# A change to a kernel

A Trainium2 kernel in raw Bass. Each change is traced through the code before it is run; then its result is given, and at the end why.

## The inputs

From the reference program:

~~~python
kernel_name = 'mk_decoder_preln_d1_seqx_r8_6e700e'
~~~

The reference program's inputs, by name, type and shape:

~~~text
x: float32 [2, 512, 128]
ctx_768: float32 [2, 77, 96]
L0_attn_W_qkv: float32 [384, 128]
L0_attn_W_o: float32 [128, 128]
L0_xattn_Wq: float32 [128, 128]
L0_xattn_bq: float32 [128]
L0_xattn_Wk: float32 [96, 128]
L0_xattn_bk: float32 [128]
L0_xattn_Wv: float32 [96, 128]
L0_xattn_bv: float32 [128]
L0_xattn_W1: float32 [128, 256]
L0_xattn_b1: float32 [256]
L0_xattn_W2: float32 [256, 128]
L0_xattn_b2: float32 [128]
L0_ffn_gate_w: float32 [128, 8]
L0_ffn_w1: float32 [8, 128, 512]
L0_ffn_w2: float32 [8, 512, 128]
~~~

## The kernel

This version passes the check below. Parts that the changes do not touch are left out, as marked.

~~~python
from contextlib import ExitStack
import numpy as np
import concourse.bass as bass
from concourse import mybir
F32 = mybir.dt.float32
BF16 = mybir.dt.bfloat16
F32R = mybir.dt.float32r
ALU = mybir.AluOpType
ACT = mybir.ActivationFunctionType
AX = mybir.AxisListType
P = 128
B, S, C, H = 2, 512, 128, 16
HD = C // H
NT = S // P
M, CT = 77, 96
MP = 80
E, CAP, FF = 8, 2 * S // 8, 512
NC = FF // P
G = 4
NG = H // G
SCALE = float(np.float32(HD ** -0.5))
EPS = 1e-5
PARTS = 3
SLOT_ROWS = PARTS * PARTS * HD
ALIBI = SLOT_ROWS
MAXROW = 96
ROWS = MAXROW + 2
VW = 32
def max_units(kind):
    if kind == "cross":
        return [(t, tuple(range(G)), M) for t in range(NT)]
    return ([(3, (h,), 4 * P) for h in range(G)] + [(2, (h,), 3 * P) for h in range(G)]
            + [(1, (0, 1), 2 * P), (1, (2, 3), 2 * P), (0, (0, 1, 2, 3), P)])
def exp_units(kind):
    if kind == "cross":
        return [(S * h, S, [(h, 0, 0, 0)]) for h in range(G)]
    units = []
    for a in (0, 2):
        for h in (a, a + 1):
            units.append((2 * S * h, S, [(h, 0, 0, 0)]))
            units.append((2 * S * h + S, S, [(h, 1, 0, 1), (h, 3, 3 * P, 3)]))
        units.append((2 * S * G + S * (a // 2), S, [(a, 2, 0, 2), (a + 1, 2, 2 * P, 2)]))
    return units
WEIGHT = {"score_slot": 0.85, "cross_slot": 0.85, "max": 0.6, "negmax": 1.0, "values": 0.9, "values_out": 0.6,
# ... lines 45 to 48 left out
VALUE_SLOTS = (2, 3, 5, 6, 7, 8, 9)
NEGROW_DELAY = 3
LEAD_UNITS = 6
def together(streams, requires, bank_users):
    clocks, places, order, done = [0.0] * len(streams), [0] * len(streams), [], {}
    holder = None
    while True:
        choice = None
        for i, stream in enumerate(streams):
            if places[i] == len(stream):
                continue
            entry = stream[places[i]][1]
            needs = requires.get(entry, [])
            if any(need not in done for need in needs):
                continue
            if holder and holder[0] != i and entry and entry[0] in bank_users["all"]:
                continue
            at = max([clocks[i]] + [done[need] for need in needs])
            if choice is None or at < choice[0]:
                choice = (at, i)
        if choice is None:
            break
        at, i = choice
        weight, entry = streams[i][places[i]]
        places[i] += 1
        clocks[i] = at + weight
        if entry:
            order.append(entry)
            done[entry] = clocks[i]
            if holder and holder[0] == i and entry[0] == holder[1]:
                holder = None
            if entry[0] in bank_users["held"]:
                holder = (i, bank_users["held"][entry[0]])
    assert all(p == len(stream) for p, stream in zip(places, streams))
    return order
def schedule():
    def weigh(*entries):
        return [(WEIGHT[entry[0]], entry) for entry in entries]
    def maxima(n):
        return weigh(*[("max", n, i) for i in range(len(max_units(KIND(n))))])
    def finish(n):
        return weigh(*[("values", n, j) for j in range(NT if KIND(n) == "self" else 1)], ("values_out", n)) \
            + [(WEIGHT["pause"], None)] + weigh(("output", n))
    def step(n, ahead=(), lead=0):
        entries = []
        add = entries.append
        slot = WEIGHT["score_slot" if KIND(n) == "self" else "cross_slot"]
        exp = [("scores", n, i) for i in range(len(exp_units(KIND(n))))]
        mx = [("max", m, i) for m in ahead for i in range(len(max_units(KIND(m))))][lead:]
        n_slots = max(len(exp), len(mx))
        chunks = [entry for _, entry in finish(n - 1)] if n not in FIRST else []
        for i in range(n_slots):
            if i < len(exp):
                add((slot, exp[i]))
            for _ in range(-(-len(mx) // (n_slots - i))):
                add((0 if i < len(exp) else slot, mx.pop(0)))
                m, last = entries[-1][1][1:]
                if last == len(max_units(KIND(m))) - 1:
                    add((0, ("negmax", m)))
                    pending.append([m, NEGROW_DELAY if KIND(n) == "self" else 1])
            if pending:
                pending[0][1] -= 1
                if pending[0][1] < 0:
                    add((0, ("negrow", pending.pop(0)[0])))
            if chunks and (i in VALUE_SLOTS if n_slots > 6 else i >= 1):
                add((0, chunks.pop(0)))
        entries.extend((slot / 2, c) for c in chunks)
        return entries
    def tail(b):
        return weigh(("onT", b), ("residual", b), ("sum", b), ("norm", b), ("xnT", 1, b), ("q2", b), ("q2parts", b),
                     ("q2read", b))
    def mlp(b):
        return weigh(("onT", B + b), ("hidden", b, 0), ("hidden", b, 1), ("mlp", b), ("sum", B + b),
                     ("norm", B + b), ("xnT", 2, b), ("gate", b), ("probs", b), ("choice", b))
    def selection(b):
        return weigh(*[("top", b, r) for r in range(ROUNDS)], ("slots", b), ("slotsT", b))
    def experts(b):
        first, last = b * E, (b + 1) * E
        entries = [("choose", first), ("gather", first), ("turn", first), ("choose", first + 1)]
        for k in range(first, last):
            entries.append(("experts_hidden", k))
            if k + 1 < last:
                entries.append(("gather", k + 1))
            if k + 2 < last:
                entries.append(("choose", k + 2))
            entries.append(("experts_out", k))
            if k > first:
                entries.append(("combine", k - 1))
            if k + 1 < last:
                entries.append(("turn", k + 1))
        entries += [("combine", last - 1), ("combined", b)]
        return [(WEIGHT["expert"], entry) for entry in entries]
    def beginning(n):
        return maxima(n) + weigh(("negmax", n)) + [(0, ("negrow", n))]
    pending = []
    attention = maxima(0) + weigh(("negmax", 0)) + maxima(1)[0:LEAD_UNITS]
    attention.insert(3 - LEAD_UNITS, (0, ("negrow", 0)))
    attention += step(0, [1, 2], LEAD_UNITS) + weigh(("context_keys",))
    for n in range(1, 2 * NG - 2):
        attention += step(n, [n + 2])
    attention += step(6) + step(7, [8, 9]) + step(8, [10]) + step(9, [11]) + step(10) + step(11) + finish(11)
    attention += beginning(12) + beginning(13) + step(12, [14]) + step(13, [15]) + step(14) + step(15) + finish(15)
    chains = [tail(b) + mlp(b) + selection(b) + weigh(("finish", b)) for b in range(B)]
    requires = {("onT", 0): [("output", 3)], ("onT", 1): [("output", 7)], ("max", 8, 0): [("q2read", 0)],
                ("max", 12, 0): [("q2read", 1)], ("onT", 2): [("output", 11), ("q2parts", 1)],
                ("onT", 3): [("output", 15), ("choice", 0)], ("weights", 0): [("output", 7)],
                ("choose", 0): [("slotsT", 0)], ("choose", E): [("slotsT", 1)],
                ("finish", 0): [("combined", 0)], ("finish", 1): [("combined", 1)],
                ("experts_hidden", 0): [("weights", 3)]}
    bank_users = {"held": {"residual": "sum", "mlp": "sum", "q2": "q2parts"},
                  "all": ("onT", "residual", "xnT", "q2", "hidden", "mlp", "gate", "choice", "slotsT", "finish")}
    return together([attention + experts(0) + experts(1)] + chains + [weigh(*[("weights", i) for i in range(4)])],
                    requires, bank_users)
GROUPS = [("self", b, g) for b in range(B) for g in range(NG)] + [("cross", b, g) for b in range(B) for g in range(NG)]
NGR = len(GROUPS)
ROUNDS = CAP // 8
FIRST = (0, 12)
def KIND(n):
    return GROUPS[n][0]
MX_FIRST, ST_FIRST = [0], [0]
for _kind, _, _ in GROUPS:
    MX_FIRST.append(MX_FIRST[-1] + len(max_units(_kind)))
    ST_FIRST.append(ST_FIRST[-1] + len(exp_units(_kind)))
def play(handlers):
    for what, *args in schedule():
        if what in handlers:
            handlers[what](*args)
def split(engine, link, parts, value, rest):
    link(engine.tensor_copy(parts[:, 0], value))
    link(engine.tensor_tensor(rest, value, parts[:, 0], ALU.subtract))
    link(engine.tensor_copy(parts[:, 1], rest))
    return engine.tensor_tensor(parts[:, 2], rest, parts[:, 1], ALU.subtract)
def decoder_block(nc, x, first, ctxw, late, rows, k_fixed, q_fixed, k2_fixed, mw1, mw2, out):
    MXB, STB = 3, 2
    ctx = ExitStack()
    with ctx:
        def sb(name, shape, dt=F32):
            return ctx.enter_context(nc.sbuf_tensor(name, shape, dt))
        def sem(name):
            return ctx.enter_context(nc.semaphore(name))
        def cut(tile, *widths):
            at, res = 0, []
            for w in widths:
                res.append(tile[:, at:at + w])
                at += w
            return res
        ps = [ctx.enter_context(nc.psum_tensor(f"bank{i}", [P, 512], F32)) for i in range(8)]
        mx_banks = [ps[2], ps[3], ps[7]]
        st_banks = [ps[4], ps[5]]
        pv_bank, tp_bank, tail_bank = ps[0], ps[1], ps[6]
        gather_banks, hid_banks, turn_bank, y_bank, comb_bank = [ps[2], ps[3]], [ps[5], ps[1]], ps[4], ps[7], ps[0]
        x_sb = sb("x_sb", [P, B, NT, C])
        xn = sb("xn", [P, B, NT, C])
        xnT = sb("xnT", [P, B, S])
        stats = sb("stats", [P, NT, 6])
        mv = sb("mv", [P, B * NT, 2])
# ... lines 205 to 211 left out
        late_sb = sb("late_sb", [P, 7 * C + 4 + E])
        woT_sb, wq_sb, w1_sb, w2_sb, iota_sb, b1_sb, bq_sb, bk_sb, gw_sb = cut(late_sb, C, C, 2 * C, 2 * C, C, 2, 1, 1, E)
        rows_sb = sb("rows_sb", [P, 2 * C])
        bv_sb, b2_sb = rows_sb[0:M, 0:C], rows_sb[:, C:2 * C]
# ... lines 216 to 225 left out
        V2s = sb("V2s", [M, B, H, VW])
        prob = [sb(f"prob{i}", [P, 5 * 2 * S]) for i in range(2)]
        nmax = [sb(f"nmax{i}", [P, NT, G]) for i in range(2)]
        nmp = [sb(f"nmp{i}", [P, NT, 2, G], BF16) for i in range(2)]
# ... lines 230 to 232 left out
        on = [sb(f"on{b}", [P, NT, C]) for b in range(B)]
        onT = [sb(f"onT{b}", [P, S]) for b in range(B)]
        mw1_sb = Ks[0][:].rearrange("p h s -> p (h s)").bitcast(F32).rearrange("p (e f) -> p e f", e=E)
        mw2_sb = Ks[1][:].rearrange("p h s -> p (h s)").bitcast(F32).rearrange("p (e c n) -> p e c n", e=E, c=NC)
        q32 = [Qs[b][:].rearrange("p h s -> p (h s)").bitcast(F32) for b in range(B)]
        h1 = [q32[b][:, 0:2 * S].rearrange("p (j s) -> p j s", j=2) for b in range(B)]
        work, sel, slot = ([q32[b][0:E, i * S:(i + 1) * S] for b in range(B)] for i in (2, 3, 4))
        ones = sb("ones", [E, S])
        top8 = sb("top8", [E, 8])
        gmax = sb("gmax", [P, NT])
        gsum = sb("gsum", [P, NT])
        pr = [sb(f"pr{b}", [P, NT, E]) for b in range(B)]
        pr_rest = sb("pr_rest", [P, NT, E])
        prs = [sb(f"prs{b}", [P, PARTS, NT, E], BF16) for b in range(B)]
        xns = [sb(f"xns{b}", [P, PARTS, NT, C], BF16) for b in range(B)]
        onehot = [sb(f"onehot{i}", [P, NT, CAP], BF16) for i in range(2)]
        scatter = [sb(f"scatter{i}", [P, S], F32R) for i in range(2)]
        ys = [sb(f"ys{i}", [P, 2, C], F32R) for i in range(2)]
        slT = [sb(f"slT{b}", [P, NT, E]) for b in range(B)]
        pslot = [sb(f"pslot{i}", [P, 1]) for i in range(2)]
        combT = [oT[b] for b in range(B)]
        hidden = [prob[0][:, i * S:(i + 1) * S] for i in range(2)]
        xin = [prob[1][:, i * CAP:(i + 1) * CAP] for i in range(2)]
        q_scr = [nc.dram_tensor(f"q_scr{i}", (PARTS, HD * H, S), BF16, kind="Internal").ap() for i in range(2 * B)]
        k_scr = [nc.dram_tensor(f"k_scr{b}", (PARTS, HD * H, S), BF16, kind="Internal").ap() for b in range(B)]
        k2_scr = nc.dram_tensor("k2_scr", (PARTS, HD * H, B * MP), BF16, kind="Internal").ap()
        s_x = [sem(f"s_x{b}") for b in range(B)]
        s_first = sem("s_first")
        s_ctxw = sem("s_ctxw")
        s_late = sem("s_late")
        s_moew = sem("s_moew")
        s_const = sem("s_const")
        s_fixed = [sem(f"s_fixed{b}") for b in range(B)]
        s_fixed2 = sem("s_fixed2")
        s_vpad = sem("s_vpad")
        s_dve = sem("s_dve")
        s_pool = sem("s_pool")
        s_identb = sem("s_identb")
        s_var = sem("s_var")
        s_rstd = sem("s_rstd")
        s_xn = sem("s_xn")
        s_centred = sem("s_centred")
# ... lines 275 to 321 left out
        s_slT = sem("s_slT")
        s_onehot = sem("s_onehot")
        s_gather = sem("s_gather")
        s_xin = sem("s_xin")
        s_pslot = sem("s_pslot")
        s_turn = sem("s_turn")
        s_scatter = sem("s_scatter")
        s_hid = sem("s_hid")
        s_gelu = sem("s_gelu")
        s_yp = sem("s_yp")
        s_yhi = sem("s_yhi")
        s_y = sem("s_y")
# ... lines 334 to 341 left out
        def _(sp):
            ROWS_OF_PART = PARTS * HD
            HALF = H // 2
            def write_q(i):
                sp.wait_ge(s_qparts, i + 1)
                sp.dma_start(q_scr[i].rearrange("p c s -> c p s"), qparts[i % 2][:]).then_inc(s_qscr, 16)
            def read_q(i, b):
                sp.wait_ge(s_qscr, 16 * (i + 1))
                if i >= B:
                    sp.wait_ge(s_st, ST_FIRST[NG * (b + 1)])
                for half in range(2):
                    for p in range(PARTS):
                        src = q_scr[i][p].rearrange("(d h) s -> d h s", d=HD)[:, HALF * half:HALF * (half + 1)]
                        src = src.rearrange("d h s -> d (h s)").unsqueeze(0).to_broadcast([PARTS, HD, HALF * S])
                        dst = Qs[b][ROWS_OF_PART * p:ROWS_OF_PART * (p + 1), HALF * half:HALF * (half + 1)]
                        sp.dma_start(dst.rearrange("p h s -> p (h s)"), src).then_inc(s_qstack[i][half], 16)
            def write_k(i, scr, width):
                sp.wait_ge(s_kparts[i], 1)
                sp.dma_start(scr.rearrange("p c s -> c p s"), kparts[i % 2][:, :, 0:width]).then_inc(s_kscr, 16)
            def read_k(i, tile, scr):
                sp.wait_ge(s_kscr, 16 * (i + 1))
                src = scr.rearrange("p (d h) s -> (p d) h s", d=HD)
                for half in range(2):
                    heads = slice(HALF * half, HALF * (half + 1))
                    for r in range(PARTS):
                        sp.dma_start(tile[ROWS_OF_PART * r:ROWS_OF_PART * (r + 1), heads], src[:, heads])\
                            .then_inc(s_kstack[i][half], 16)
# ... lines 369 to 386 left out
            read_k(1, Ks[1], k_scr[1])
            def negmax(n):
                kind, b, g = GROUPS[n]
                sp.wait_ge(s_nmT, n + 1)
                sp.dma_start(Qs[b][MAXROW:ROWS, G * g:G * g + G], nmT[n % 2][:]).then_inc(s_nmrow[n % 2], 16)
            def context_keys():
                sp.dma_start(K2s[SLOT_ROWS:ROWS], k2_fixed).then_inc(s_fixed2, 16)
                write_k(2, k2_scr, B * MP)
                read_k(2, K2s, k2_scr)
            def weights(i):
                if i == 0:
                    sp.wait_ge(s_st, ST_FIRST[B * NG])
                tile, src = ((mw1_sb, mw1), (mw2_sb, mw2))[i // 2]
                half = slice(i % 2 * (E // 2), (i % 2 + 1) * (E // 2))
                sp.dma_start(tile[:, half], src[:, half]).then_inc(s_moew, 16)
            def finish(b):
                sp.wait_ge(s_fin, b + 1)
                sp.dma_start(out.rearrange("b (t p) c -> p b t c", p=P)[:, b], x_sb[:, b]).then_inc(s_out, 16)
# ... lines 405 to 409 left out
        def _(pool):
            links = 0
            def link(ins):
                nonlocal links
                links += 1
                ins.then_inc(s_pool, 1)
                pool.wait_ge(s_pool, links)
            def rstd_of(n, b):
                pool.wait_ge(s_var, n + 1)
                pool.tensor_tensor(rstd[:, NT * b:NT * b + NT], veps[:, NT * b:NT * b + NT], neghalf[:],
                                   ALU.pow).then_inc(s_rstd, 1)
            link(pool.memset(neghalf[:], -0.5))
            pool.memset(V2s[:], 0.0).then_inc(s_vpad, 1)
            pool.memset(Vs[0][:], 0.0).then_inc(s_vpad, 1)
            rstd_of(0, 0)
            link(pool.memset(maskb[:], 0.0))
            pool.affine_select(out=maskb[:], in_=maskb[:], compare_op=ALU.is_ge, fill=-1e30, base=0,
                               pattern=[[-1, P]], channel_multiplier=1).then_inc(s_const, 1)
            pool.wait_ge(s_vpad, 2)
            pool.memset(V2s[:, :, :, HD:HD + 1], 1.0).then_inc(s_vpad, 1)
            pool.memset(Vs[0][:, :, :, HD:HD + 1], 1.0).then_inc(s_vpad, 1)
            rstd_of(1, 1)
            pool.memset(Vs[1][:], 0.0).then_inc(s_vpad, 1)
            pool.wait_ge(s_vpad, 5)
            pool.memset(Vs[1][:, :, :, HD:HD + 1], 1.0).then_inc(s_vpad, 1)
            for i, width in ((1, S), (2, B * MP)):
                pool.wait_ge(s_kfull, i + 1)
                if i == 2:
                    pool.wait_ge(s_kscr, 16)
                split(pool, link, kparts[i % 2][:, :, 0:width], full[2][:, 0:width], rest[2][:, 0:width])\
                    .then_inc(s_kparts[i], 1)
                pool.wait_ge(s_kparts[i], 1)
            link(pool.memset(ones[:], 1.0))
            def scores(n, i):
                if KIND(n) == "cross":
                    return
                at, width, blocks = exp_units("self")[i]
                pool.wait_ge(s_exp, ST_FIRST[n] + i + 1)
                nb = len(blocks)
                if nb == 1:
                    v = prob[n % 2][:, at:at + P].unsqueeze(1)
                else:
                    step = blocks[1][2]
                    v = prob[n % 2][:, at:at + S].rearrange("p (n s) -> p n s", s=P)[:, 0:step // P + 1:step // P, :]
                pool.affine_select(out=v, in_=v, compare_op=ALU.is_ge, fill=0.0, base=0,
                                   pattern=[[0, nb], [1, P]], channel_multiplier=-1).then_inc(s_causal, 1)
            def reciprocal_deviation(i):
                b = i % B
                rstd_of(B + i, b)
                if i < B:
                    if i == 0:
                        pool.wait_ge(s_late, 32)
                    pool.wait_ge(s_centred, i + 1)
                    pool.tensor_tensor(x_sb[:, b], x_sb[:, b], b2_sb.unsqueeze(1).to_broadcast([P, NT, C]), ALU.add)\
                        .then_inc(s_b2, 1)
            def split_tokens(ln, b):
                if ln == 2:
                    pool.wait_ge(s_norm, B + b + 1)
                    split(pool, link, xns[b], xn[:, b], rest[2][:].rearrange("p (t c) -> p t c", t=NT))\
                        .then_inc(s_xns, 1)
            def split_probs(b):
                pool.wait_ge(s_pr, b + 1)
                split(pool, link, prs[b], pr[b][:], pr_rest[:]).then_inc(s_prs, 1)
            play({"scores": scores, "xnT": split_tokens, "choice": split_probs,
                  "norm": reciprocal_deviation})
        @block.scalar
        def _(act):
            def copy_xnT(i, b, bank):
                act.wait_ge(s_xnTp, i + 1)
                act.copy(xnT[:, b], bank[:]).then_inc(s_xnT, 1)
            def copy_values(b):
                act.wait_ge(s_vp, b + 1)
                act.wait_ge(s_vpad, 4 + 2 * b)
                act.copy(Vs[b][:, :, :, 0:HD], v_banks[b][:].rearrange("p (t h d) -> p t h d", t=NT, d=HD))\
                    .then_inc(s_v, 1)
            def scale_queries(b):
                act.wait_ge(s_qp, b + 1)
                act.activation(full[3 * b][:], q_banks[b][:], ACT.Copy, scale=SCALE).then_inc(s_qfull, 1)
            def copy_keys(i, width):
                act.wait_ge(s_kp, i + 1)
                if i == 2:
                    act.wait_ge(s_kparts[1], 1)
                if i < B:
                    act.copy(full[1 + i][:, 0:width], k_banks[i][:, 0:width]).then_inc(s_kfull, 1)
                else:
                    act.activation(full[2][:, 0:width], k_banks[i][:, 0:width], ACT.Identity, bias=bk_sb[:, 0:1])\
                        .then_inc(s_kfull, 1)
# ... lines 497 to 502 left out
            for b in range(B):
                act.copy(V2s[:, b, :, 0:HD], v_banks[2][0:M, b * C:(b + 1) * C].rearrange("p (h d) -> p h d", d=HD))\
                    .then_inc(s_v, 1)
            act.wait_ge(s_late, 32)
            copy_keys(2, B * MP)
            def negmax_out(n):
                act.wait_ge(s_nmTp, n + 1)
                if n >= 2:
                    act.wait_ge(s_nmrow[n % 2], 16 * (n // 2))
                act.copy(nmT[n % 2][:], tp_bank[:].bitcast(BF16)[0:2 * G, 0:S]).then_inc(s_nmT, 1)
            def scores(n, i):
                rows = P if KIND(n) == "self" else M
                at, width, blocks = exp_units(KIND(n))[i]
                seq = ST_FIRST[n] + i
                act.wait_ge(s_st, seq + 1)
                if n >= 2:
                    act.wait_ge(s_pv, n - 1)
                act.activation(prob[n % 2][0:rows, at:at + width], st_banks[seq % STB][0:rows, 0:width],
                               ACT.Exp).then_inc(s_exp, 1)
            def values_out(n):
                act.wait_ge(s_pv, n + 1)
                if n >= 2:
                    act.wait_ge(s_oTp, n - 1)
                act.copy(oT[n % 2][:], pv_bank[:]).then_inc(s_oT, 1)
            def scale_tokens(i):
                b = i % B
                act.wait_ge(s_centred, i + 1)
                act.wait_ge(s_rstd, B + i + 1)
                for t in range(NT):
                    ins = act.activation(xn[:, b, t], xn[:, b, t], ACT.Copy, scale=rstd[:, NT * b + t:NT * b + t + 1])
                ins.then_inc(s_norm, 1)
            def hidden_mlp(b, j):
                act.wait_ge(s_h1p, 2 * b + j + 1)
                act.activation(h1[b][:, j], tail_bank[:], ACT.Relu, bias=b1_sb[:, j:j + 1]).then_inc(s_h1, 1)
            def gate(b):
                act.wait_ge(s_gz, b + 1)
                act.activation(pr[b][:], pr[b][:], ACT.Exp).then_inc(s_gexp, 1)
            def turn(k):
                act.wait_ge(s_turn, k + 1)
                if k >= 2:
                    act.wait_ge(s_comb, k - 1)
                act.copy(scatter[k % 2][:], turn_bank[:].bitcast(BF16)[:, 0:S]).then_inc(s_scatter, 1)
            def experts_hidden(k):
                act.wait_ge(s_hid, k + 1)
                if k >= 2:
                    act.wait_ge(s_yp, k - 1)
                act.activation(hidden[k % 2], hid_banks[k % 2][:], ACT.Gelu).then_inc(s_gelu, 1)
            def experts_out(k):
                act.wait_ge(s_yp, k + 1)
                act.wait_ge(s_pslot, k + 1)
                if k >= 2:
                    act.wait_ge(s_comb, k - 1)
                act.activation(ys[k % 2][:, 0], y_bank[:, 0:C], ACT.Copy, scale=pslot[k % 2][:, 0:1])\
                    .then_inc(s_yhi, 1)
            def gathered(b):
                act.wait_ge(s_comb, E * (b + 1))
                act.copy(combT[b][:], comb_bank[:]).then_inc(s_combT, 1)
            play({"negrow": negmax_out, "norm": scale_tokens, "combined": gathered, "scores": scores, "values_out": values_out,
                  "xnT": lambda ln, b: copy_xnT(B * ln + b, b, tail_bank), "hidden": hidden_mlp, "gate": gate,
                  "turn": turn, "experts_hidden": experts_hidden, "experts_out": experts_out})
        @block.vector
        def _(dve):
            links = 0
            def link(ins):
                nonlocal links
                links += 1
                ins.then_inc(s_dve, 1)
                dve.wait_ge(s_dve, links)
            def statistics(b):
                for t in range(NT):
                    ins = dve.bn_stats(stats[:, t], x_sb[:, b, t])
                link(ins)
                for t in range(NT):
                    ins = dve.bn_aggr(mv[:, NT * b + t], stats[:, t])
                link(ins)
                dve.tensor_scalar(veps[:, NT * b:NT * b + NT], mv[:, NT * b:NT * b + NT, 1], EPS, None, ALU.add)\
                    .then_inc(s_var, 1)
            def normalise_tokens(n, b):
                dve.wait_ge(s_rstd, n + 1)
                for t in range(NT):
                    i = NT * b + t
                    ins = dve.tensor_scalar(xn[:, b, t], x_sb[:, b, t], mv[:, i, 0:1], rstd[:, i:i + 1],
                                            ALU.subtract, ALU.mult)
                ins.then_inc(s_xn, 1)
                dve.wait_ge(s_xn, n + 1)
            def split_queries(i, value):
                if i >= B:
                    dve.wait_ge(s_qscr, 16 * (i - 1))
                split(dve, link, qparts[i % 2], value, rest[0][:]).then_inc(s_qparts, 1)
            def cross_queries(b):
                dve.wait_ge(s_qp, B + b + 1)
                dve.tensor_scalar(full[0][:], tail_bank[:], bq_sb[:, 0:1], SCALE, ALU.add, ALU.mult)\
                    .then_inc(s_q2full, 1)
                dve.wait_ge(s_q2full, b + 1)
                split_queries(B + b, full[0][:])
# ... lines 598 to 615 left out
            def maxima(n, i):
                t, heads, keys = max_units(KIND(n))[i]
                seq = MX_FIRST[n] + i
                dve.wait_ge(s_mx, seq + 1)
                bank = mx_banks[seq % MXB][:, 0:len(heads) * keys].rearrange("p (h k) -> p h k", k=keys)
                dve.tensor_reduce(nmax[n % 2][:, t, heads[0]:heads[0] + len(heads)], bank, AX.X, ALU.max,
                                  negate=True).then_inc(s_mxfree, 1)
            def negmax(n):
                dve.wait_ge(s_mxfree, MX_FIRST[n + 1])
                if n >= 2:
                    dve.wait_ge(s_nmTp, n - 1)
                link(dve.tensor_copy(nmp[n % 2][:, :, 0, :], nmax[n % 2][:]))
                dve.tensor_tensor(nmp[n % 2][:, :, 1, :], nmax[n % 2][:], nmp[n % 2][:, :, 0, :], ALU.subtract)\
                    .then_inc(s_nmp, 1)
            def output(n):
                kind, b, g = GROUPS[n]
                dve.wait_ge(s_oTp, n + 1)
                tp = tp_bank[:].rearrange("p (t h w) -> p t h w", t=NT, w=VW)
                link(dve.reciprocal(rden[:], tp[:, :, :, HD]))
                w = G * HD
                o = on[b][:, :, w * g:w * g + w].rearrange("p t (h d) -> p t h d", d=HD)
                dve.tensor_tensor(o, tp[:, :, :, 0:HD], rden[:].unsqueeze(3).to_broadcast([P, NT, G, HD]),
                                  ALU.mult).then_inc(s_on, 1)
                dve.wait_ge(s_on, n + 1)
            def copy_onT(i):
                dve.wait_ge(s_onTp, i + 1)
                dve.tensor_copy(onT[i % B][:], tail_bank[:]).then_inc(s_onT, 1)
            def add_residual(i, b):
                dve.wait_ge(s_resp, i + 1)
                if i >= B:
                    dve.wait_ge(s_b2, i - B + 1)
                xb = x_sb[:, b].rearrange("p t c -> p (t c)")
                dve.tensor_tensor(xb, tail_bank[:], xb, ALU.add).then_inc(s_res, 1)
                dve.wait_ge(s_res, i + 1)
                statistics(b)
                for t in range(NT):
                    ins = dve.tensor_scalar(xn[:, b, t], x_sb[:, b, t], mv[:, NT * b + t, 0:1], None, ALU.subtract)
                ins.then_inc(s_centred, 1)
            def gate(b):
                dve.wait_ge(s_gate, b + 1)
                z = tail_bank[:, 0:NT * E].rearrange("p (n e) -> p n e", e=E)
                link(dve.tensor_reduce(gmax[:], z, AX.X, ALU.max))
                dve.tensor_tensor(pr[b][:], z, gmax[:].unsqueeze(2).to_broadcast([P, NT, E]), ALU.subtract)\
                    .then_inc(s_gz, 1)
            def probs(b):
                dve.wait_ge(s_gexp, b + 1)
                link(dve.tensor_reduce(gsum[:], pr[b][:], AX.X, ALU.add))
                link(dve.reciprocal(gsum[:], gsum[:]))
                dve.tensor_tensor(pr[b][:], pr[b][:], gsum[:].unsqueeze(2).to_broadcast([P, NT, E]), ALU.mult)\
                    .then_inc(s_pr, 1)
                dve.wait_ge(s_pr, b + 1)
            def choice(b):
                dve.wait_ge(s_prT, b + 1)
                dve.tensor_copy(work[b], tail_bank[0:E, :]).then_inc(s_work, 1)
                dve.wait_ge(s_work, b + 1)
            def top(b, r):
                link(dve.max(top8[:], work[b]))
                link(dve.match_replace(work[b], top8[:], work[b], -1.0))
            def slots(b):
                link(dve.tensor_scalar(sel[b], work[b], 0.0, None, ALU.is_lt))
                link(dve.tensor_tensor_scan(slot[b], sel[b], ones[:], 0.0, ALU.add, ALU.mult))
                dve.tensor_tensor(slot[b], slot[b], sel[b], ALU.mult).then_inc(s_slot, 1)
            def slotsT(b):
                dve.wait_ge(s_slotT, b + 1)
                dve.tensor_copy(slT[b][:], tail_bank[:, 0:NT * E].rearrange("p (t n) -> p t n", t=NT)).then_inc(s_slT, 1)
                dve.wait_ge(s_slT, b + 1)
            def choose(k):
                b, e = divmod(k, E)
                if k >= 2:
                    dve.wait_ge(s_turn, k - 1)
                dve.tensor_tensor(onehot[k % 2][:], iota_sb.unsqueeze(1).to_broadcast([P, NT, CAP]),
                                  slT[b][:, :, e:e + 1].to_broadcast([P, NT, CAP]), ALU.is_equal)\
                    .then_inc(s_onehot, 1)
            def gather(k):
                dve.wait_ge(s_gather, k + 1)
                if k >= 2:
                    dve.wait_ge(s_hid, k - 1)
                bank = gather_banks[k % 2]
                dve.tensor_copy(xin[k % 2], bank[:, 0:CAP]).then_inc(s_xin, 1)
                if k >= 2:
                    dve.wait_ge(s_y, k - 1)
                dve.tensor_reduce(pslot[k % 2][:], bank[:, CAP:CAP + PARTS], AX.X, ALU.add).then_inc(s_pslot, 1)
            def experts_out(k):
                dve.wait_ge(s_yhi, k + 1)
                dve.wait_ge(s_pslot, k + 1)
                dve.scalar_tensor_tensor(ys[k % 2][:, 1], y_bank[:, 0:C], pslot[k % 2][:, 0:1], ys[k % 2][:, 0],
                                         ALU.mult, ALU.subtract).then_inc(s_y, 1)
            def finish(b):
                dve.wait_ge(s_combTp, b + 1)
                xb = x_sb[:, b].rearrange("p t c -> p (t c)")
                dve.tensor_tensor(xb, tail_bank[:], xb, ALU.add).then_inc(s_fin, 1)
            play({"max": maxima, "negmax": negmax, "output": output, "onT": copy_onT,
                  "sum": lambda i: add_residual(i, i % B),
                  "q2parts": cross_queries,
                  "gate": gate, "probs": probs,
                  "choice": choice, "top": top, "slots": slots, "slotsT": slotsT, "choose": choose,
                  "gather": gather, "experts_out": experts_out, "finish": finish})
        @block.tensor
        def _(pe):
            def transposed(bank, tiles):
                for t in range(NT):
                    src = tiles(t)
                    ins = pe.transpose(bank[0:src.shape[1], t * P:t * P + P], src, ident_sb)
                return ins
            pe.wait_ge(s_first, 16)
            for b in range(B):
                pe.wait_ge(s_xn, b + 1)
                transposed(ps[2 + b], lambda t: xn[:, b, t]).then_inc(s_xnTp, 1)
                pe.wait_ge(s_xnT, b + 1)
                pe.matmul(k_banks[b][:], wqkvT_sb[:, C:2 * C], xnT[:, b], start=True, stop=True).then_inc(s_kp, 1)
                pe.matmul(q_banks[b][:], wqkvT_sb[:, 0:C], xnT[:, b], start=True, stop=True).then_inc(s_qp, 1)
                for t in range(NT):
                    ins = pe.matmul(v_banks[b][:, t * C:(t + 1) * C], xnT[:, b, t * P:(t + 1) * P],
                                    wqkvT_sb[:, 2 * C:3 * C], start=True, stop=True)
                ins.then_inc(s_vp, 1)
# ... lines 731 to 744 left out
            def operands(n):
                kind, b, g = GROUPS[n]
                if kind == "self":
                    return Qs[b][0:ROWS, G * g:G * g + G], Ks[b][0:ROWS, G * g:G * g + G]
                return Qs[b][0:ROWS, G * g:G * g + G], K2s[0:ROWS, G * g:G * g + G, MP * b:MP * b + M]
            def max_scores(n, i):
                kind, b, g = GROUPS[n]
# ... lines 752 to 773 left out
                ins.then_inc(s_mx, 1)
            def negmax(n):
                pe.wait_ge(s_nmp, n + 1)
                take("outputs", (s_nmT, n + 1))
                for t in range(NT):
                    ins = pe.transpose(tp_bank[:].bitcast(BF16)[0:2 * G, t * P:(t + 1) * P],
                                       nmp[n % 2][:, t].rearrange("p i h -> p (i h)"), identb[:])
                ins.then_inc(s_nmTp, 1)
            def scores(n, i):
                kind, b, g = GROUPS[n]
                q, k = operands(n)
# ... lines 785 to 815 left out
            users = {}
            def take(bank, user):
                if bank in users:
                    pe.wait_ge(*users[bank])
                users[bank] = user
            def output(n):
                pe.wait_ge(s_oT, n + 1)
                take("outputs", (s_on, n + 1))
                transposed(tp_bank, lambda t: oT[n % 2][:, t * P:(t + 1) * P]).then_inc(s_oTp, 1)
            def turn_on(i):
                pe.wait_ge(s_on, NG * (i + 1))
                take("tail", (s_onT, i + 1))
                transposed(tail_bank, lambda t: on[i % B][:, t]).then_inc(s_onTp, 1)
            def residual(b):
                pe.wait_ge(s_late, 32)
                pe.wait_ge(s_onT, b + 1)
                take("tail", (s_res, b + 1))
                for t in range(NT):
                    ins = pe.matmul(tail_bank[:, t * C:(t + 1) * C], onT[b][:, t * P:(t + 1) * P], woT_sb, start=True,
                                    stop=True)
                ins.then_inc(s_resp, 1)
            def turn_xn(ln, b):
                i = B * ln + b
                pe.wait_ge(s_norm, i - B + 1)
                take("tail", (s_xnT, i + 1))
                transposed(tail_bank, lambda t: xn[:, b, t]).then_inc(s_xnTp, 1)
            def q2(b):
                pe.wait_ge(s_xnT, B + b + 1)
                take("tail", (s_q2full, b + 1))
                pe.matmul(tail_bank[:], wq_sb, xnT[:, b], start=True, stop=True).then_inc(s_qp, 1)
            def hidden_mlp(b, j):
                pe.wait_ge(s_onT, B + b + 1)
                take("tail", (s_h1, 2 * b + j + 1))
                pe.matmul(tail_bank[:], w1_sb[:, j * C:(j + 1) * C], onT[b][:], start=True, stop=True).then_inc(s_h1p, 1)
            def mlp(b):
                pe.wait_ge(s_h1, 2 * b + 2)
                take("tail", (s_res, B + b + 1))
                for t in range(NT):
                    for j in range(2):
                        ins = pe.matmul(tail_bank[:, t * C:(t + 1) * C], h1[b][:, j, t * P:(t + 1) * P],
                                        w2_sb[:, j * C:(j + 1) * C], start=(j == 0), stop=(j == 1),
                                        skip_group_check=True)
                ins.then_inc(s_resp, 1)
            def gate(b):
                pe.wait_ge(s_xnT, 2 * B + b + 1)
                take("tail", (s_gz, b + 1))
                for t in range(NT):
                    ins = pe.matmul(tail_bank[:, t * E:(t + 1) * E], xnT[:, b, t * P:(t + 1) * P], gw_sb, start=True,
                                    stop=True)
                ins.then_inc(s_gate, 1)
            def choice(b):
                pe.wait_ge(s_pr, b + 1)
                take("tail", (s_work, b + 1))
                transposed(tail_bank, lambda t: pr[b][:, t]).then_inc(s_prT, 1)
            def slots(b):
                pe.wait_ge(s_slot, b + 1)
                take("tail", (s_slT, b + 1))
                for t in range(NT):
                    ins = pe.transpose(tail_bank[:, t * E:(t + 1) * E], slot[b][:, t * P:(t + 1) * P],
                                       ident_sb[0:E, 0:E])
                ins.then_inc(s_slotT, 1)
            def gather(k):
                b, e = divmod(k, E)
                pe.wait_ge(s_onehot, k + 1)
                pe.wait_ge(s_xns, b + 1)
                pe.wait_ge(s_prs, b + 1)
                if k >= 2:
                    pe.wait_ge(s_pslot, k - 1)
                bank = gather_banks[k % 2]
                for t in range(NT):
                    for i in range(PARTS):
                        pe.matmul(bank[:, 0:CAP], xns[b][:, i, t], onehot[k % 2][:, t], start=(t == 0 and i == 0),
                                  stop=(t == NT - 1 and i == PARTS - 1), skip_group_check=True)
                for t in range(NT):
                    ins = pe.matmul(bank[:, CAP:CAP + PARTS], onehot[k % 2][:, t], prs[b][:, :, t, e],
                                    start=(t == 0), stop=(t == NT - 1), skip_group_check=True)
                ins.then_inc(s_gather, 1)
            def turn(k):
                if k >= 1:
                    pe.wait_ge(s_scatter, k)
                for t in range(NT):
                    ins = pe.transpose(turn_bank[:].bitcast(BF16)[:, t * P:(t + 1) * P], onehot[k % 2][:, t],
                                       identb[:])
                ins.then_inc(s_turn, 1)
            def experts_hidden(k):
                b, e = divmod(k, E)
                if k == 0:
                    pe.wait_ge(s_moew, 64)
                pe.wait_ge(s_xin, k + 1)
                if k >= 2:
                    pe.wait_ge(s_gelu, k - 1)
                for c in range(NC):
                    ins = pe.matmul(hid_banks[k % 2][:, c * CAP:(c + 1) * CAP], mw1_sb[:, e, c * P:(c + 1) * P],
                                    xin[k % 2], start=(c == 0), stop=True, skip_group_check=True)
                ins.then_inc(s_hid, 1)
            def experts_out(k):
                b, e = divmod(k, E)
                pe.wait_ge(s_gelu, k + 1)
                if k >= 1:
                    pe.wait_ge(s_y, k)
                for c in range(NC):
                    ins = pe.matmul(y_bank[:, 0:C], hidden[k % 2][:, c * CAP:(c + 1) * CAP], mw2_sb[:, e, c],
                                    start=(c == 0), stop=(c == NC - 1))
                ins.then_inc(s_yp, 1)
            def combine(k):
                b, e = divmod(k, E)
                pe.wait_ge(s_y, k + 1)
                pe.wait_ge(s_scatter, k + 1)
                if e == 0 and b:
                    pe.wait_ge(s_combT, b)
                for i in range(2):
                    ins = pe.matmul(comb_bank[:], ys[k % 2][:, i], scatter[k % 2][:], start=(e == 0 and i == 0),
                                    stop=(e == E - 1 and i == 1))
                ins.then_inc(s_comb, 1)
            def finish(b):
                pe.wait_ge(s_combT, b + 1)
                take("tail", (s_fin, b + 1))
                transposed(tail_bank, lambda t: combT[b][:, t * P:(t + 1) * P]).then_inc(s_combTp, 1)
            play({"finish": finish, "max": max_scores, "negrow": negmax, "scores": scores, "values": values, "output": output,
                  "onT": turn_on, "residual": residual, "xnT": turn_xn, "q2": q2, "hidden": hidden_mlp, "mlp": mlp,
                  "gate": gate, "choice": choice, "slotsT": slots, "gather": gather, "turn": turn, "experts_hidden": experts_hidden,
                  "experts_out": experts_out, "combine": combine})
def bf16_parts(v):
    out = []
    for _ in range(PARTS):
        hi = (v.view(np.uint32) & np.uint32(0xFFFF0000)).view(np.float32)
        out.append((hi.view(np.uint32) >> 16).astype(np.uint16))
        v = (v - hi).astype(np.float32)
    return np.stack(out)
def fixed_rows(rows, width):
    out = np.zeros((ROWS - SLOT_ROWS, H, width), np.uint16)
    for row, bits in rows:
        out[row - SLOT_ROWS] = bits
    return out
def shape_constants():
    slopes = np.float32([(2.0 ** -0.5) ** (i + 1) for i in range(H)])
    alibi = bf16_parts(np.ascontiguousarray(-(slopes[:, None] * np.arange(S, dtype=np.float32)[None, :])))
    one = np.uint16(0x3F80)
    return {
        "k_fixed": fixed_rows([(ALIBI + i, alibi[i]) for i in range(PARTS)] + [(MAXROW, one), (MAXROW + 1, one)], S),
        "q_fixed": fixed_rows([(ALIBI + i, one) for i in range(PARTS)], S),
        "k2_fixed": fixed_rows([(MAXROW, one), (MAXROW + 1, one)], B * MP),
    }
def kernel(x, ctx_768, L0_attn_W_qkv, L0_attn_W_o, L0_xattn_Wq, L0_xattn_bq, L0_xattn_Wk, L0_xattn_bk,
# ... lines 960 to 964 left out
    def channel_first(w):
        return w.reshape(w.shape[0], H, HD).transpose(0, 2, 1).reshape(w.shape[0], C)
    wqkvT = a(L0_attn_W_qkv).T
    padded = np.zeros((CT, B, MP), np.float32)
# ... lines 969 to 987 left out
    for name, v in data.items():
        v = np.ascontiguousarray(v)
        arrays[f"in_{name}"] = v
        t = nc.dram_tensor(f"in_{name}", v.shape, mybir.dt.from_np(v.dtype), kind="ExternalInput").ap()
        args[name] = t.bitcast(BF16) if v.dtype == np.uint16 else t
    out = nc.dram_tensor("out", (B, S, C), F32, kind="ExternalOutput").ap()
# ... lines 994 to 997 left out
~~~

## The check

Each version is built for the chip and then run in the instruction-level simulator with its race detector on. The run must end, and the outputs must be finite and agree with the reference within bounds. A version can fail by a data race, a semaphore race, a deadlock, NaN or inf, wrong values, a read of memory that it has not written, or a refusal by the build. The simulator fills memory that was never written with NaN and refuses most reads of bytes that still belong to an earlier tile.

## Change 1, to the kernel above

~~~diff
--- before.py
+++ after.py
@@ -146,23 +146,28 @@
     attention += step(0, [1, 2], LEAD_UNITS) + weigh(("context_keys",))
     for n in range(1, 2 * NG - 2):
         attention += step(n, [n + 2])
-    attention += step(6) + step(7, [8, 9]) + step(8, [10]) + step(9, [11]) + step(10) + step(11) + finish(11)
-    attention += beginning(12) + beginning(13) + step(12, [14]) + step(13, [15]) + step(14) + step(15) + finish(15)
+    attention += step(6) + step(7) + finish(7)
+    for n in (8, 12):
+        attention += step(n, [n + 2]) + step(n + 1, [n + 3]) + step(n + 2) + step(n + 3) + finish(n + 3)
     chains = [tail(b) + mlp(b) + selection(b) + weigh(("finish", b)) for b in range(B)]
-    requires = {("onT", 0): [("output", 3)], ("onT", 1): [("output", 7)], ("max", 8, 0): [("q2read", 0)],
-                ("max", 12, 0): [("q2read", 1)], ("onT", 2): [("output", 11), ("q2parts", 1)],
+    requires = {("onT", 0): [("output", 3)], ("onT", 1): [("output", 7)], ("max", 8, 0): [("q2read", 0), ("negmax", 7)],
+                ("max", 12, 0): [("q2read", 1), ("negmax", 11)], ("onT", 2): [("output", 11), ("q2parts", 1)],
                 ("onT", 3): [("output", 15), ("choice", 0)], ("weights", 0): [("output", 7)],
                 ("choose", 0): [("slotsT", 0)], ("choose", E): [("slotsT", 1)],
                 ("finish", 0): [("combined", 0)], ("finish", 1): [("combined", 1)],
                 ("experts_hidden", 0): [("weights", 3)]}
+    for n in (8, 12):
+        requires[("scores", n, 0)] = [("negrow", n), ("negmax", n + 1)]
+        requires[("scores", n + 1, 0)] = [("negrow", n + 1)]
     bank_users = {"held": {"residual": "sum", "mlp": "sum", "q2": "q2parts"},
                   "all": ("onT", "residual", "xnT", "q2", "hidden", "mlp", "gate", "choice", "slotsT", "finish")}
-    return together([attention + experts(0) + experts(1)] + chains + [weigh(*[("weights", i) for i in range(4)])],
+    return together([attention + experts(0) + experts(1)] + chains + [weigh(*[("weights", i) for i in range(4)])]
+                    + [beginning(n) + beginning(n + 1) for n in (8, 12)],
                     requires, bank_users)
 GROUPS = [("self", b, g) for b in range(B) for g in range(NG)] + [("cross", b, g) for b in range(B) for g in range(NG)]
 NGR = len(GROUPS)
 ROUNDS = CAP // 8
-FIRST = (0, 12)
+FIRST = (0, 8, 12)
 def KIND(n):
     return GROUPS[n][0]
 MX_FIRST, ST_FIRST = [0], [0]
@@ -470,7 +475,16 @@
             def split_probs(b):
                 pool.wait_ge(s_pr, b + 1)
                 split(pool, link, prs[b], pr[b][:], pr_rest[:]).then_inc(s_prs, 1)
-            play({"scores": scores, "xnT": split_tokens, "choice": split_probs,
+            def choose(k):
+                b, e = divmod(k, E)
+                if e == 0:
+                    pool.wait_ge(s_slT, b + 1)
+                if k >= 2:
+                    pool.wait_ge(s_turn, k - 1)
+                pool.tensor_tensor(onehot[k % 2][:], iota_sb.unsqueeze(1).to_broadcast([P, NT, CAP]),
+                                  slT[b][:, :, e:e + 1].to_broadcast([P, NT, CAP]), ALU.is_equal)\
+                    .then_inc(s_onehot, 1)
+            play({"choose": choose, "scores": scores, "xnT": split_tokens, "choice": split_probs,
                   "norm": reciprocal_deviation})
         @block.scalar
         def _(act):
@@ -537,6 +551,11 @@
             def gate(b):
                 act.wait_ge(s_gz, b + 1)
                 act.activation(pr[b][:], pr[b][:], ACT.Exp).then_inc(s_gexp, 1)
+            def gather(k):
+                act.wait_ge(s_gather, k + 1)
+                if k >= 2:
+                    act.wait_ge(s_hid, k - 1)
+                act.copy(xin[k % 2], gather_banks[k % 2][:, 0:CAP]).then_inc(s_xin, 1)
             def turn(k):
                 act.wait_ge(s_turn, k + 1)
                 if k >= 2:
@@ -559,7 +578,7 @@
                 act.copy(combT[b][:], comb_bank[:]).then_inc(s_combT, 1)
             play({"negrow": negmax_out, "norm": scale_tokens, "combined": gathered, "scores": scores, "values_out": values_out,
                   "xnT": lambda ln, b: copy_xnT(B * ln + b, b, tail_bank), "hidden": hidden_mlp, "gate": gate,
-                  "turn": turn, "experts_hidden": experts_hidden, "experts_out": experts_out})
+                  "gather": gather, "turn": turn, "experts_hidden": experts_hidden, "experts_out": experts_out})
         @block.vector
         def _(dve):
             links = 0
@@ -679,19 +698,9 @@
                 dve.wait_ge(s_slotT, b + 1)
                 dve.tensor_copy(slT[b][:], tail_bank[:, 0:NT * E].rearrange("p (t n) -> p t n", t=NT)).then_inc(s_slT, 1)
                 dve.wait_ge(s_slT, b + 1)
-            def choose(k):
-                b, e = divmod(k, E)
-                if k >= 2:
-                    dve.wait_ge(s_turn, k - 1)
-                dve.tensor_tensor(onehot[k % 2][:], iota_sb.unsqueeze(1).to_broadcast([P, NT, CAP]),
-                                  slT[b][:, :, e:e + 1].to_broadcast([P, NT, CAP]), ALU.is_equal)\
-                    .then_inc(s_onehot, 1)
             def gather(k):
                 dve.wait_ge(s_gather, k + 1)
-                if k >= 2:
-                    dve.wait_ge(s_hid, k - 1)
                 bank = gather_banks[k % 2]
-                dve.tensor_copy(xin[k % 2], bank[:, 0:CAP]).then_inc(s_xin, 1)
                 if k >= 2:
                     dve.wait_ge(s_y, k - 1)
                 dve.tensor_reduce(pslot[k % 2][:], bank[:, CAP:CAP + PARTS], AX.X, ALU.add).then_inc(s_pslot, 1)
@@ -708,8 +717,7 @@
                   "sum": lambda i: add_residual(i, i % B),
                   "q2parts": cross_queries,
                   "gate": gate, "probs": probs,
-                  "choice": choice, "top": top, "slots": slots, "slotsT": slotsT, "choose": choose,
-                  "gather": gather, "experts_out": experts_out, "finish": finish})
+                  "choice": choice, "top": top, "slots": slots, "slotsT": slotsT, "gather": gather, "experts_out": experts_out, "finish": finish})
         @block.tensor
         def _(pe):
             def transposed(bank, tiles):
@@ -881,6 +889,7 @@
                 pe.wait_ge(s_prs, b + 1)
                 if k >= 2:
                     pe.wait_ge(s_pslot, k - 1)
+                    pe.wait_ge(s_xin, k - 1)
                 bank = gather_banks[k % 2]
                 for t in range(NT):
                     for i in range(PARTS):
~~~

### Trace

1. The diff, in order.
   - `schedule()`: the maxima of groups 8, 9, 12 and 13 move to a stream of their own, `beginning(n) + beginning(n + 1)`. `requires` gains entries, `finish(7)` becomes explicit, and `FIRST` becomes (0, 8, 12). This touches the order of `mx_banks`, `nmax`, `nmp`, `tp_bank`, `nmT` and the Qs rows 96..97.
   - Pool: new `choose`, touching `onehot`, `iota_sb`, `slT`, `s_slT`, `s_turn` and `s_onehot`.
   - ACT: new `gather`, touching `xin`, `gather_banks`, `s_gather`, `s_hid` and `s_xin`.
   - DVE: loses `choose` and the copy to `xin`, and keeps `pslot`.
   - PE: `gather` adds `pe.wait_ge(s_xin, k - 1)`.

2. Does `together` still place every entry? `("scores", 8, 0)` needs negrow 8 and negmax 9. They need max 8, which needs q2read 0 (chain 0, behind output 3) and negmax 7 (step 5). `("scores", 12, 0)` needs negmax 13, which leads to max 12, then q2read 1 (behind output 7) and negmax 11 (step 9). No cycle exists. A holder is released by `sum` or `q2parts`, which have no requirement.

3. Do max entries keep the sequence that `MX_FIRST[n] + i` assumes? Max 8 follows negmax 7, and max 9 follows in the same stream. Step 8 begins with `scores 8,0`, after negmax 9, so max 10 is behind it. Max 11 is in step 9, and max 12 needs negmax 11. Max 14 lies behind `scores 12,0`, hence behind negmax 13. The bank rotation seq % 3 is unbroken.

4. Does negrow stay in order, since `s_nmTp >= n + 1` counts by n? Nothing names negrow 7 in the requirement of max 8.
   - By hand, step 5 has 11 maxima over 11 slots. Negmax 7 falls at the last one, at clock T, with `pending` at 3, reduced at once to 2.
   - In step 6 it goes 1, 0, -1, so negrow 7 is placed at T + 3 * 0.85 = T + 2.55.
   - Negrow 8 is at the earliest T + 4 * 0.6 + 1.0 = T + 3.4, so 7 comes first.
   - At the second junction, negrow 11 is placed after one cross slot, T + 0.85, against T + 3.4 for negrow 12.
   - Negrow 10 lies behind `scores 9,0`, which needs negrow 9. Negrow 14 lies behind `scores 13,0`, which needs negrow 13.

5. Buffers of the moved negrows. DVE `negmax(9)` waits `s_nmTp >= 8`, which is negrow 7, earlier in the order. ACT for n = 8 waits `s_nmrow[0] >= 64`, the DMAs of groups 0, 2, 4 and 6, so a completion of one DMA cannot stand in for another. `tp_bank` is guarded by `take("outputs", ...)` in PE order, whatever the interleaving of output and negrow. Qs[0] is rewritten only after `s_st >= ST_FIRST[4]`; Qs[1] after `ST_FIRST[8]`, and q2read 1 follows output 7. The bodies of `max_scores`, `scores` and `values` are partly left out, so their own waits are not judged.

6. Finish chunks. Step 8 would have placed `finish(7)`; 8 is now in `FIRST` and `finish(7)` stands before it. `finish(11)` comes from the loop at n = 8, and `finish(15)` at n = 12. Each output is made once, in order. ACT `scores(8)` waits `s_pv >= 7`, values 6, which was placed in step 7.

7. Pool `choose`: who writes its operands? `iota_sb` is in `late_sb`; Pool passed `pool.wait_ge(s_late, 32)` at norm 0, earlier in its stream. `slT[0]` is covered at k = 0 by `s_slT >= 1`, `slT[1]` at k = 8 by `s_slT >= 2`, and k = 9..15 follow on the same queue. Overwriting `onehot[0]` at k = 2 waits `s_turn >= 1`. Turn 0 follows gather 0 on PE, and the Trainium skill on TensorE says that matmuls complete in program order, so both readers are done. At k = 8 it is `s_turn >= 7`, at k = 15 `s_turn >= 14`. All operands are SBUF, so the PSUM ban on Pool is not met. The Q7 cores each read and write their own partitions here.

8. Can Pool block? `choose(k+2)` stands in iteration k (choose 8 and 9 in the second preamble), while turn k ended iteration k-1 (or stands in the preamble for 0 and 8). Every wait refers to an earlier entry of one serial order.

9. ACT `gather`. k = 0: `s_gather >= 1`, then `xin[0]` is written over `prob[1]`. Group 15's values on PE precede gather 0 on that queue, so those reads are complete. k = 2 waits `s_hid >= 1`, the reader of `xin[0]` at k = 0; k = 15 waits `s_hid >= 14`. ACT may read PSUM, and both sides are fp32. `s_xin` is incremented by ACT only and reaches PE as k + 1.

10. Bank reuse at k = 2: ps[2] now has two readers. `pe.wait_ge(s_pslot, 1)` covers DVE and the added `pe.wait_ge(s_xin, 1)` covers ACT. At k = 15 both are 14.

11. What else did the DVE `s_xin` and `s_onehot` order for PE? Both implied that DVE had passed output 15. `hid_banks[1]` is ps[1] = `tp_bank`, which DVE output 15 reads. Does PE `experts_hidden(1)` still come after that read? `s_xin >= 2` is ACT's, and ACT `gather(1)` stands before ACT `experts_out(0)` with its `s_pslot` wait, so that gives nothing. But `("onT", 3)` requires output 15 and choice 0; choice 0 precedes slotsT 0. Its stream is ready once output 15 and choice 0 are done, while the expert stream still waits for slotsT 0, which follows choice 0 and every top round, so onT 3 is placed before choose 0. PE `turn_on(3)` waits `s_on >= 16`, which is output 15. The weight of "expert" is left out, but several entries separate the two places. ps[2], ps[3] and ps[7] were released through negmax, negrow and scores 15.

12. ACT copies `bank[:, 0:CAP]` and DVE reduces `bank[:, CAP:CAP + PARTS]`, both on `s_gather`, with nothing between them. The bytes are disjoint and both accesses are reads, so values cannot race in memory. The Trainium skill's PSUM page, however, counts two engines reading one bank and quadrant together as a collision on silicon. The check is a simulator; whether its detector reports two reads is not shown. This stays open as the main risk.

13. `pslot[k%2]` is still guarded by `s_y >= k - 1`, which follows ACT's read through `s_yhi`. `ys` is untouched.

14. Weighing up: order, counts and buffer reuse all close. The riskiest new access is ACT's read of `gather_banks` beside DVE's; its reuse is closed by `pe.wait_ge(s_xin, k - 1)`, but its overlap with DVE is read against read. Should a fault be met, it would be a bank conflict there. The forecast is that the version passes.

Verdict before the run: it passes the check (chance of passing: 77 in 100).

### Result

The version was refused by the build.

~~~text
AssertionError: tensor_tensor on nc.gpsimd: is_equal with in0 dt.float32, in1 dt.float32 and out dt.bfloat16 has no Pool-engine datapath: with a floating-point out the Pool engine runs only pow, or add, subtract and mult on floating-point inputs (neuron-cc: NCC_IBIR766 "the Pool engine only supports pow/add/subtract/mult for float TensorTensor", or NCC_IXCG966 / NCC_IXCG083 when in0 is a 32- or 64-bit integer); use nc.vector.tensor_tensor
  line 414, in decoder_block: @block.gpsimd
  line 487, in _: play({"choose": choose, "scores": scores, "xnT": split_tokens, "choice": split_probs,
  line 180, in play: handlers[what](*args)
  line 484, in choose: pool.tensor_tensor(onehot[k % 2][:], iota_sb.unsqueeze(1).to_broadcast([P, NT, CAP]),
~~~

## Trying a fix

The build refuses the `pool.tensor_tensor` in Pool `choose` while tracing `play`, before any simulation. `iota_sb` is a cut of `late_sb` and `slT` is built by `sb`, both dt.float32; `onehot` is BF16, and the operation is `ALU.is_equal`. With a floating-point output the message allows Pool only pow, or add, subtract and mult. The change set this off by moving `choose` from DVE to Pool; trace step 7 checked its ordering, not its operation. The other printed Pool `tensor_tensor` calls use pow, subtract and add. The comparison must run on an engine that has it: the message names `nc.vector`, which ran these lines in the passing version. Only `choose` returns there; the new schedule, the ACT copy to `xin` and the PE wait on it stay.

~~~diff
--- before.py
+++ after.py
@@ -476,14 +476,5 @@
                 pool.wait_ge(s_pr, b + 1)
                 split(pool, link, prs[b], pr[b][:], pr_rest[:]).then_inc(s_prs, 1)
-            def choose(k):
-                b, e = divmod(k, E)
-                if e == 0:
-                    pool.wait_ge(s_slT, b + 1)
-                if k >= 2:
-                    pool.wait_ge(s_turn, k - 1)
-                pool.tensor_tensor(onehot[k % 2][:], iota_sb.unsqueeze(1).to_broadcast([P, NT, CAP]),
-                                  slT[b][:, :, e:e + 1].to_broadcast([P, NT, CAP]), ALU.is_equal)\
-                    .then_inc(s_onehot, 1)
-            play({"choose": choose, "scores": scores, "xnT": split_tokens, "choice": split_probs,
+            play({"scores": scores, "xnT": split_tokens, "choice": split_probs,
                   "norm": reciprocal_deviation})
         @block.scalar
@@ -699,4 +690,11 @@
                 dve.tensor_copy(slT[b][:], tail_bank[:, 0:NT * E].rearrange("p (t n) -> p t n", t=NT)).then_inc(s_slT, 1)
                 dve.wait_ge(s_slT, b + 1)
+            def choose(k):
+                b, e = divmod(k, E)
+                if k >= 2:
+                    dve.wait_ge(s_turn, k - 1)
+                dve.tensor_tensor(onehot[k % 2][:], iota_sb.unsqueeze(1).to_broadcast([P, NT, CAP]),
+                                  slT[b][:, :, e:e + 1].to_broadcast([P, NT, CAP]), ALU.is_equal)\
+                    .then_inc(s_onehot, 1)
             def gather(k):
                 dve.wait_ge(s_gather, k + 1)
@@ -718,5 +716,6 @@
                   "q2parts": cross_queries,
                   "gate": gate, "probs": probs,
-                  "choice": choice, "top": top, "slots": slots, "slotsT": slotsT, "gather": gather, "experts_out": experts_out, "finish": finish})
+                  "choice": choice, "top": top, "slots": slots, "slotsT": slotsT, "choose": choose,
+                  "gather": gather, "experts_out": experts_out, "finish": finish})
         @block.tensor
         def _(pe):
~~~

The refused Pool instruction is gone, and the DVE form built before. `s_onehot` keeps one producer and one increment per `choose`; it again tells PE that DVE has passed output 15, so `tp_bank` is free for `hid_banks[1]`. DVE waits only for `turn` entries placed earlier. What the refusal may have hidden is the untested rest: the reordered maxima against left-out waits, and ACT reading `gather_banks` beside DVE. A pass is still the likelier outcome. Chance of passing: 83 in 100.

The patched version failed with a data race.

~~~text
PsumBankConflict: PSUM bank conflict (core 0): Activation READ(bank2) and the earlier DVE READ(bank2) both use PSUM bank 2, partitions 0-31, and nothing orders them: the earlier instruction is DVE instruction #345 and engine Activation is only synchronized with DVE instructions through #344. Two engines may not access one 2048-byte PSUM bank within the same 32-partition quadrant at the same time, reads included and whether or not their bytes overlap (here partitions 0-127 on DVE and 0-127 on Activation): the bank is one single-ported RAM per partition and the hardware does not arbitrate. On trn2 the NEFF runs to completion and NRT reports TRAINIUM_NC_ERROR_TYPE_PSUM_COLLISION (NRT_EXEC_COMPLETED_WITH_ERR, code 1004), a colliding read can return corrupted data and a colliding Activation or DVE write is mostly dropped; measured for every pairing of a PE write, an Activation read or write and a DVE read or write in one block, clean across quadrants and across banks. Order the two with a semaphore wait, or put them on different banks. (neuron-cc's scheduler fences such pairs, in a pass c
~~~

### A second try, on top of the first

The build's refusal is gone; a second fault that it hid now shows, the overlap that trace step 12 left open. Core 0, bank 2 fits `gather_banks[0]`, ps[2]. Change 1 moved the `xin` copy to ACT and left the `pslot` reduction on DVE, so both wait only for `s_gather`. DVE instruction #345 is likely the first reduction: ACT knows DVE through #344, likely `choose(0)`, by way of `s_onehot` and PE. Disjoint columns do not help, as both use partitions 0-127 of one bank; the message is cut after its advice. A repair by a wait must order the pair for every k. DVE waiting for `s_xin` at k + 1 does so and keeps the copy on ACT. The printed `y_bank` pair already has `s_yhi`.

~~~diff
--- before.py
+++ after.py
@@ -702,4 +702,5 @@
                 if k >= 2:
                     dve.wait_ge(s_y, k - 1)
+                dve.wait_ge(s_xin, k + 1)
                 dve.tensor_reduce(pslot[k % 2][:], bank[:, CAP:CAP + PARTS], AX.X, ALU.add).then_inc(s_pslot, 1)
             def experts_out(k):
~~~

ACT's (k+1)th `s_xin` increment now stands between its copy and DVE's reduction, for both banks. PE still refills a bank only after `s_pslot` and `s_xin` at k - 1. The new wait closes no cycle: ACT `gather(k)` needs PE's gather k and hidden k-2, and ACT's earlier entries need only earlier work. The run had passed through attention up to the first gather, so the remaining risk is a later expert step. Chance of passing: 91 in 100.

The patched version passed the check.

The pass confirms that DVE's comparison builds and that ordering the two bank readers ends the reported conflict; no chip ran it. The patch cures both faults. It gives up Pool's `choose` and the overlap of ACT's copy with DVE's reduction. In try 2, "both wait only for `s_gather`" is true only at k = 0 and 1: later ACT also waits for `s_hid`, DVE for `s_y`.

## Why change 1 failed

The message supplies the first rule: a Pool `tensor_tensor` is judged by its operation and dtypes, so correct waits do not make a float comparison legal. DVE held it before the change.

The Trainium skill's PSUM page supplies the second: on a chip, two engines reading one bank and quadrant at once collide, even at disjoint columns. Formerly DVE did both the copy and the reduction, so two engines never read a gather bank together.

The trace in hindsight. Step 7 went wrong. "All operands are SBUF, so the PSUM ban on Pool is not met" treated memory placement as the whole legality test. Operation and dtypes were never checked, though `ALU.is_equal`, `BF16` for `onehot` and the `F32` default were printed. Every earlier Pool `tensor_tensor` printed uses pow, add or subtract. That contrast called for a check.

Step 11 names the "expert" weight, which is not printed. With any positive weight `together` places `onT 3` before `gather 0`, so its conclusion on ps[1] holds for the change as made. The patched version puts `choose` back behind output 15 on DVE, so `s_onehot` supplies the order again.

Step 12 found the second fault and left it open. Its "values cannot race in memory" was too weak a comfort, since colliding reads can return wrong data. Step 14 then named the right place for the second fault but let "read against read" carry the forecast of a pass; the second run reported just that pair. Its "Should a fault be met, it would be a bank conflict there" was false for the first run, which the build refused. The patched version orders it.

Step 4 has one wrong number. Step 9 of the schedule has four `finish(8)` chunks and only three slots with i >= 1, so `output 8` is appended with weight slot / 2 = 0.425. Negrow 11 is therefore placed at T + 0.425 + 0.85 = T + 1.275, not T + 0.85. That is still before T + 3.4, so the order it concluded holds.

To carry over. When an elementwise instruction moves to Pool, check its operation together with input and output dtypes against what the Pool datapath accepts for that instruction; SBUF placement and correct waits do not make a float `tensor_tensor` with `is_equal` legal there. When one of two accesses to the same PSUM bank and quadrant moves to another engine, make sure that something orders the two, even if both are reads.
